# A change to a kernel

A Trainium2 kernel in raw Bass. Each change is traced through the code before it is run; then its result is given, and at the end why.

## The inputs

From the reference program:

~~~python
kernel_name = 'mk_flamingo_gated_d4_seqx_r4_766c80'
~~~

The reference program's inputs, by name, type and shape:

~~~text
x: float32 [4, 512, 512]
ctx_1024: float32 [4, 512, 256]
fside_BxSx2_0: float32 [4, 512, 2]
g_xattn: float32 [4]
g_ffn: float32 [4]
L0_xattn_Wq: float32 [512, 512]
L0_xattn_bq: float32 [512]
L0_xattn_Wk: float32 [256, 512]
L0_xattn_bk: float32 [512]
L0_xattn_Wv: float32 [256, 512]
L0_xattn_bv: float32 [512]
L0_xattn_Wkv_dca: float32 [256, 1024]
L0_xattn_bkv_dca: float32 [1024]
L0_xattn_qn_w: float32 [32]
L0_xattn_qn_b: float32 [32]
L0_xattn_kn_w: float32 [32]
L0_xattn_kn_b: float32 [32]
L0_xattn_kn_dca_w: float32 [32]
L0_xattn_kn_dca_b: float32 [32]
L0_xattn_Wo: float32 [512, 512]
L0_xattn_bo: float32 [512]
L0_ffn_up_weight: float32 [2048, 512]
L0_ffn_down_weight: float32 [512, 2048]
L0_ffn_up_scale: float32 [2048]
L0_ffn_down_scale: float32 [512]
L0_ffn_output_scale: float32 [1]
L1_xattn_Wq: float32 [128, 256]
L1_xattn_bq: float32 [128]
L1_xattn_Wk: float32 [128, 256]
L1_xattn_bk: float32 [128]
L1_ffn_weight: int8 [512, 512]
L1_ffn_w_scale: float32 [512, 1]
L1_ffn_bias: float32 [512]
L2_xattn_in_proj_w: float32 [512, 256]
L2_xattn_conv_w: float32 [512, 4]
L2_xattn_conv_b: float32 [512]
L2_xattn_x_proj_w: float32 [48, 512]
L2_xattn_dt_proj_w: float32 [512, 16]
L2_xattn_dt_proj_b: float32 [512]
L2_xattn_A_log: float32 [512, 16]
L2_xattn_D: float32 [512]
L2_ffn_gate_w: float32 [8, 512]
L2_ffn_w_gate: float32 [8, 512, 352]
L2_ffn_w_up: float32 [8, 512, 352]
L2_ffn_w_down: float32 [8, 352, 512]
L3_xattn_Wq: float32 [512, 512]
L3_xattn_Wkv: float32 [256, 1024]
L3_xattn_Wout: float32 [512, 512]
L3_xattn_bout: float32 [512]
L3_ffn_Wsh_up: float32 [2, 512, 256]
L3_ffn_Wsh_down: float32 [2, 256, 512]
L3_ffn_Wrt_up: float32 [16, 512, 256]
L3_ffn_Wrt_down: float32 [16, 256, 512]
L3_ffn_W_router: float32 [512, 16]
~~~

## The kernel

This version passes the check below. Parts that the changes do not touch are left out, as marked.

~~~python
from contextlib import ExitStack
import numpy as np
import concourse.bass as bass
from concourse import mybir
F32 = mybir.dt.float32
F16 = mybir.dt.float16
I8 = mybir.dt.int8
I32 = mybir.dt.int32
U32 = mybir.dt.uint32
ACT = mybir.ActivationFunctionType
ALU = mybir.AluOpType
AX = mybir.AxisListType
P = 128
B, S, D, C = 4, 512, 512, 256
T = B * S
NT = T // P
# ... lines 17 to 24 left out
    def __init__(self, engine, sem, base=0):
        self.engine, self.sem, self.base, self.n = engine, sem, base, 0
    def link(self, instruction):
        self.n += 1
        instruction.then_inc(self.sem, 1)
        self.engine.wait_ge(self.sem, self.base + self.n)
class Env:
    def __init__(self, nc, stack, ins):
        self.nc, self.ins, self.stack, self.names = nc, ins, stack, 0
        self.sems, self.live = [], ExitStack()
    def sem(self, name):
        self.names += 1
        handle = self.live.enter_context(self.nc.semaphore(f"{name}_{self.names}"))
        self.sems.append(handle)
        return handle
    def dma_sem(self, name):
        self.names += 1
        return self.stack.enter_context(self.nc.semaphore(f"{name}_{self.names}"))
# ... lines 43 to 52 left out
            def _(pool):
                for r in runs:
                    pool.sem_clear(r)
        self.live.close()
        self.sems, self.live = [], ExitStack()
    def keep(self, name, shape, dt):
        return self.stack.enter_context(self.nc.sbuf_tensor(name, shape, dt))
def tiles_of(nc, ctx, tag):
    def sb(name, shape, dt=F32):
        return ctx.enter_context(nc.sbuf_tensor(f"{tag}_{name}", shape, dt))
    def ps(name, shape, dt=F32):
        return ctx.enter_context(nc.psum_tensor(f"{tag}_{name}", shape, dt))
    return sb, ps
def at(tile, t):
    return tile[:, bass.ds(t, 1), :].rearrange("p a d -> p (a d)")
def row_of(ap, n):
    return ap.rearrange("(a n) -> a n", a=1).to_broadcast([P, n])
def setup_block(nc, env):
    env.x = env.keep("x_res", [P, NT, D], F32)
    env.ctx_hi = env.keep("ctx_hi", [P, KC, T], F16)
    env.ctx_lo = env.keep("ctx_lo", [P, KC, T], F16)
    env.th = env.keep("tanh_gates", [P, 8], F32)
    env.id32 = env.keep("ident32", [P, P], F32)
    env.id16 = env.keep("ident16", [P, P], F16)
    env.stats = env.keep("x_stats", [P, NT, 6], F32)
    env.eps5, env.eps6 = env.keep("eps5", [P, 1], F32), env.keep("eps6", [P, 1], F32)
    ins = env.ins
    with ExitStack() as ctx:
        sb, _ = tiles_of(nc, ctx, "su")
        ctx32 = sb("ctx32", [P, KC, T])
        graw = sb("graw", [P, 8])
        x_in, ctx_in, g_in = env.sem("x_in"), env.sem("ctx_in"), env.sem("gates_in")
        cleared, hi_done, done = env.sem("ident_cleared"), env.sem("ctx_hi_done"), env.sem("setup_done")
        block = ctx.enter_context(nc.Block())
        @block.sync
        def _(sp):
            sp.dma_start(ctx32[:], ins["ctx_t"].rearrange("(k p) t -> p k t", p=P)).then_inc(ctx_in, 16)
            sp.dma_start(graw[:, 0:4], row_of(ins["g_xattn"], 4)).then_inc(g_in, 16)
            sp.dma_start(graw[:, 4:8], row_of(ins["g_ffn"], 4)).then_inc(g_in, 16)
            sp.dma_start(env.x[:], ins["x"].rearrange("(t p) d -> p t d", p=P)).then_inc(x_in, 16)
            sp.wait_ge(x_in, 16)
        @block.gpsimd
        def _(pool):
            nc.gpsimd.memset(env.eps5[:], 1e-5).then_inc(done, 1)
            nc.gpsimd.memset(env.eps6[:], 1e-6).then_inc(done, 1)
            nc.gpsimd.memset(env.id32[:], 0.0).then_inc(cleared, 1)
            nc.gpsimd.memset(env.id16[:], 0.0).then_inc(cleared, 1)
            pool.wait_ge(cleared, 2)
            for m in (env.id32, env.id16):
                nc.gpsimd.affine_select(out=m[:], in_=m[:], compare_op=ALU.not_equal, fill=1.0, base=0,
                                        pattern=[[-1, P]], channel_multiplier=1).then_inc(done, 1)
        @block.scalar
        def _(act):
            act.wait_ge(g_in, 32)
            nc.scalar.activation(env.th[:], graw[:], ACT.Tanh).then_inc(done, 1)
            act.wait_ge(ctx_in, 16)
            nc.scalar.activation(env.ctx_hi[:], ctx32[:], ACT.Copy, scale=SC).then_inc(hi_done, 1)
        @block.vector
        def _(dve):
            dve.wait_ge(hi_done, 1)
            nc.vector.scalar_tensor_tensor(out=env.ctx_lo[:], in0=ctx32[:], scalar=SC, in1=env.ctx_hi[:],
                                           op0=ALU.mult, op1=ALU.subtract).then_inc(done, 1)
            dve.wait_ge(done, 6)
# ... lines 116 to 121 left out
        last = nc.vector.bn_aggr(out=agg[:, t, :], in_=env.stats[:, t, :])
# ... lines 123 to 125 left out
def norm_block(nc, env, y_hi, y_lo, rows=None, fresh=False):
    NY = 4
    with ExitStack() as ctx:
        env.count += 1
        sb, ps = tiles_of(nc, ctx, f"ln{env.count}")
# ... lines 131 to 137 left out
        block = ctx.enter_context(nc.Block())
        @block.sync
        def _(sp):
            if rows is not None:
                for t in range(NT):
                    sp.wait_ge(y_ready, t + 1)
                    sp.dma_start(rows[t * P:(t + 1) * P, :], y[:, t % NY, :]).then_inc(row_out[t % NY], 16)
                for i in range(NY):
                    sp.wait_ge(row_out[i], 16 * NT // NY)
# ... lines 147 to 185 left out
        def _(act):
            act.wait_ge(var_ready, 1)
            root(nc, rstd[:], agg[:, :, 1], env.eps5, P).then_inc(root_done, 1)
            for t in range(0, NT, 2):
                for u in range(2):
                    act.wait_ge(t_ready, t + u + 1)
# ... lines 192 to 200 stand in the diff
        sb, ps = tiles_of(nc, ctx, f"rt{env.count}")
        sem = env.sem
# ... lines 203 to 207 left out
        hot, hot2, tops = sb("hot", [P, NT, n_exp]), sb("hot2", [P, NT, n_exp]), sb("tops", [P, NT, 2])
        cs = sb("cs", [P, 1])
        both, tri, ones = sb("both", [P, NT, n_exp], F16), sb("tri", [P, P], F16), sb("ones", [P, P], F16)
# ... lines 211 to 225 stand in the diff
        shifted, exped, own = env.sem("logits_shifted"), env.sem("logits_exp"), env.sem("router_dve")
        block = ctx.enter_context(nc.Block())
# ... lines 228 to 230 left out
        def _(sp):
            sp.dma_start(w32[:], w_router.rearrange("(k p) e -> p k e", p=P)).then_inc(w_in, 16)
        @block.gpsimd
        def _(pool):
            nc.gpsimd.iota(rampi[:], pattern=[[1, n_exp]], base=0, channel_multiplier=0).then_inc(ramp_done, 1)
# ... lines 236 to 241 stand in the diff
            nc.gpsimd.affine_select(out=tri[:], in_=tri[:], compare_op=ALU.is_ge, fill=0.0, base=-1,
                                    pattern=[[1, P]], channel_multiplier=-1).then_inc(tri_done, 1)
        @block.scalar
        def _(act):
            act.wait_ge(w_in, 16)
            nc.scalar.activation(w_hi[:], w32[:], ACT.Copy, scale=SW).then_inc(hi_done, 1)
            act.wait_ge(shifted, 1)
            nc.scalar.activation(prob[:], logit[:], ACT.Exp).then_inc(exped, 1)
        @block.tensor
        def _(pe):
# ... lines 252 to 261 left out
            pe.wait_ge(hot_ready, 1)
            for out, m in ((p_rank, tri), (p_total, ones)):
# ... lines 264 to 278 stand in the diff
            dve.wait_ge(logit_done, 1)
            c.link(nc.vector.tensor_scalar(logit[:], pl[:], 1.0 / (SY * SW), None, ALU.mult))
            c.link(nc.vector.tensor_reduce(red[:], logit[:], AX.X, ALU.max))
            nc.vector.tensor_tensor(logit[:], logit[:], over_e(red[:]), ALU.subtract).then_inc(shifted, 1)
# ... lines 283 to 293 left out
            if renorm:
                c.link(nc.vector.tensor_tensor(red[:], top[:, :, 0], top[:, :, 1], ALU.add))
                c.link(nc.vector.reciprocal(inv[:], red[:]))
                for j in range(2):
                    last = nc.vector.tensor_tensor(tops[:, :, j], top[:, :, j], inv[:], ALU.mult)
# ... lines 299 to 311 stand in the diff
                c.link(nc.vector.tensor_tensor(before[:, t, :], before[:, t - 1, :], p_total[:, t - 1, :], ALU.add))
            c.link(nc.vector.tensor_tensor(need[:], before[:, NT - 1, :], p_total[:, NT - 1, :], ALU.add))
# ... lines 314 to 320 left out
            c.link(nc.vector.scalar_tensor_tensor(out=where[:], in0=base[:, 0:n_exp].unsqueeze(1).to_broadcast(
                [P, NT, n_exp]), scalar=float(SLOTS), in1=where[:], op0=ALU.mult, op1=ALU.add))
# ... lines 323 to 331 stand in the diff
            c.link(nc.vector.scalar_tensor_tensor(out=slotf[:], in0=tile[:], scalar=-float(P), in1=slotf[:],
                                                  op0=ALU.mult, op1=ALU.add))
            def spread(v, n):
                return v.rearrange("p t j -> p (t j)").unsqueeze(2).to_broadcast([P, 2 * NT, n])
            c.link(nc.vector.tensor_tensor(hot_p[:], ramp_pf[:].unsqueeze(1).to_broadcast([P, 2 * NT, P]),
# ... lines 337 to 345 stand in the diff
                                                      op0=ALU.is_ge, op1=ALU.add))
# ... lines 347 to 353 stand in the diff
    chunks = [min(P, inner - i) for i in range(0, inner, P)]
    NC = len(chunks)
# ... lines 356 to 358 left out
    TB = T // 512
    with ExitStack() as ctx:
        env.count += 1
        sb, ps = tiles_of(nc, ctx, f"ex{env.count}")
# ... lines 363 to 375 left out
        po = [ps(f"po{i}", [P, D]) for i in range(TPB)]
# ... lines 377 to 380 left out
        dn_done, acc_done, own = env.sem("down_done"), env.sem("acc_done"), env.sem("expert_dve")
        block = ctx.enter_context(nc.Block())
# ... lines 383 to 419 left out
        def _(pool):
            nc.gpsimd.memset(acc[:], 0.0).then_inc(acc0, 1)
# ... lines 422 to 524 left out
        def _(dve):
# ... lines 526 to 556 left out
            def add(e, tb, final):
                for j in range(TPB):
                    t = tb * TPB + j
                    r = (e * SPE + tb) * TPB + j
                    dve.wait_ge(dn_done, r + 1)
# ... lines 562 to 572 left out
            def expert(e, w, ahead):
                final = not ahead
# ... lines 575 to 584 left out
            if n_exp > 2:
                with dve.Fori(0, n_exp // EPI - 1) as i:
                    e = i * EPI
                    expert(e, 0, True)
# ... lines 589 to 596 stand in the diff
    chunks = [min(P, inner - i) for i in range(0, inner, P)]
    NC, full, rest = len(chunks), inner // P, inner % P
    n_dn = 2 if rest else 1
    smid = {"silu": 64.0, "gelu": 256.0}[kind]
# ... lines 601 to 607 stand in the diff
        up32, dn32 = sb("up32", [P, 2, n_up, KD, inner]), sb("dn32", [P, 2, NC, D])
        up16 = [sb(f"up16{h}", [P, 2, n_up, KD, inner], F16) for h in "hl"]
        dn16 = [sb(f"dn16{h}", [P, 2, NC, D], F16) for h in "hl"]
        cur, g = sb("cur", [P, 2, HS], I32), sb("g", [P, 2, HS, D])
        y16 = [sb(f"y16{h}", [P, 2, KD, SLOTS], F16) for h in "hl"]
        mid = sb("mid", [P, 2, SLOTS])
# ... lines 614 to 642 stand in the diff
        def down_pieces(t, w):
            return [t[:, w, 0:full, :]] + ([t[0:rest, w, full, :]] if rest else [])
        @block.sync
        def _(sp):
            def load(s, w, reuse):
                if reuse:
                    sp.wait_ge(up_ready, n_up * (s - 1))
                    sp.sem_inc(load_go, 1)
                    sp.wait_ge(dn_ready, n_dn * (s - 1))
                    sp.sem_inc(load_go, 1)
# ... lines 653 to 659 left out
                if rest:
                    sp.dma_start(dn32[0:rest, w, full, :],
                                 w_down[bass.ds(e, 1), full * P:inner, :].rearrange("e p n -> p (e n)")
                                 ).then_inc(dn_in[w], 16)
# ... lines 664 to 685 stand in the diff
                if reuse:
                    pool.wait_ge(g_T, s - 1)
                    pool.sem_inc(g_go, 1)
                nc.gpsimd.tensor_copy(cur[:, w, :], step_token[:, bass.ds(s * HS, HS)]).then_inc(cur_done, 1)
                pool.wait_ge(cur_done, s + 1)
                pool.sem_inc(g_go, 1)
# ... lines 692 to 721 stand in the diff
                pe.wait_ge(g_in[w], 16 * turns(s, w))
                if reuse:
# ... lines 724 to 745 left out
            def down(s, w, first):
                pe.wait_ge(dn_ready, n_dn * (s + 1))
                pe.wait_ge(lo_done, NC * (s + 1))
                for h in range(HS):
                    if not first:
                        pe.wait_ge(o_done, HS * (s - 1) + h + 1)
# ... lines 752 to 758 left out
                    last.then_inc(dn_done, 1)
            def step(s, w, first, early, last):
                if not last:
                    transposes(s + 1, 1 - w, True)
                up(s, w, first)
                if not first:
# ... lines 765 to 771 stand in the diff
                act.wait_ge(g_T, s + 1)
                if reuse:
# ... lines 774 to 776 left out
            def up_high(s, w, j, reuse):
                act.wait_ge(up_in[w], 8 * n_up * turns(s, w))
                if reuse:
                    act.wait_ge(up_done, NC * (s - 1))
                nc.scalar.activation(up16[0][:, w, j, :, :], up32[:, w, j, :, :], ACT.Copy, scale=SW).then_inc(up_hi, 1)
            def down_high(s, w, reuse):
                act.wait_ge(dn_in[w], 8 * n_dn * turns(s, w))
                if reuse:
                    act.wait_ge(dn_done, HS * (s - 1))
                for a, b in zip(down_pieces(dn16[0], w), down_pieces(dn32, w)):
                    nc.scalar.activation(a, b, ACT.Copy, scale=SW).then_inc(dn_hi, 1)
            def chunk(s, w, c, first, early):
# ... lines 789 to 797 left out
                if not early:
# ... lines 799 to 808 stand in the diff
                for c in range(NC):
                    chunk(s, w, c, first, early)
                    if not last and c < n_up:
                        up_high(s + 1, 1 - w, c, not first)
                if not first:
                    results(s - 1, 1 - w)
                if not last:
                    down_high(s + 1, 1 - w, not first)
            y_high(0, 0, False)
            for j in range(n_up):
# ... lines 819 to 825 stand in the diff
                dve.wait_ge(yh_done, s + 1)
                nc.vector.scalar_tensor_tensor(out=y16[1][:, w, :, :], in0=pT[:],
                                               scalar=SY, in1=y16[0][:, w, :, :], op0=ALU.mult, op1=ALU.subtract).then_inc(yl_done, 1)
# ... lines 829 to 833 left out
            def down_low(s, w):
                for i, (a, b, c) in enumerate(zip(*(down_pieces(t, w) for t in (dn16[1], dn32, dn16[0])))):
                    dve.wait_ge(dn_hi, n_dn * s + i + 1)
                    nc.vector.scalar_tensor_tensor(out=a, in0=b, scalar=SW, in1=c, op0=ALU.mult,
                                                   op1=ALU.subtract).then_inc(dn_ready, 1)
# ... lines 839 to 848 left out
            def step(s, w, first, early, last):
                if not last:
                    y_low(s + 1, 1 - w)
                for c in range(NC):
                    chunk(s, w, c)
                    if not last and c < n_up:
                        up_low(s + 1, 1 - w, c)
                if not last:
                    down_low(s + 1, 1 - w)
            y_low(0, 0)
            for j in range(n_up):
# ... lines 860 to 886 stand in the diff
        env.count += 1
        y_hi = ctx.enter_context(nc.sbuf_tensor(f"y_hi{env.count}", [P, KD, T], F16))
        y_lo = ctx.enter_context(nc.sbuf_tensor(f"y_lo{env.count}", [P, KD, T], F16))
        rows = nc.dram_tensor(f"normalised{index}", (T, D), F32, kind="Internal").ap()
# ... lines 891 to 911 stand in the diff
    TAIL = P if rope else P - 16
    ins = env.ins
# ... lines 914 to 916 left out
    with ExitStack() as ctx:
        env.count += 1
        sb, _ = tiles_of(nc, ctx, f"aw{env.count}")
        stage = {key: sb(f"st_{key}", [P, kk, D]) for key, _, kk in jobs}
        mean = sb("mean", [P, KD, D // 16])
        rows = sb("rows", [w["nb"], D])
# ... lines 923 to 925 left out
        sem = env.sem
        w_in = {key: sem(f"w_in_{key}") for key, _, _ in jobs}
        rows_in, small_in, rows_out = sem("bias_rows_in"), sem("small_in"), sem("bias_rows_out")
# ... lines 929 to 936 left out
        block = ctx.enter_context(nc.Block())
# ... lines 938 to 960 left out
        def _(pool):
            ch = Chain(pool, pown)
            g = nc.gpsimd
            if not rope:
                mask = w["mask"]
                ch.link(g.memset(mask[:], 1.0))
                ch.link(g.affine_select(out=mask[:, 0:1], in_=mask[:, 0:1], compare_op=ALU.is_ge, fill=0.0,
                                        base=TAIL - 1, pattern=[[0, 1]], channel_multiplier=-1))
                ch.link(g.affine_select(out=mask[:, 1:2], in_=mask[:, 1:2], compare_op=ALU.is_ge, fill=0.0,
                                        base=-TAIL, pattern=[[0, 1]], channel_multiplier=1))
# ... lines 971 to 986 left out
            if not rope:
                g.affine_select(out=crow[:, 2, :], in_=crow[:, 2, :], compare_op=ALU.is_ge, fill=0.0,
                                base=TAIL - 1, pattern=[[-1, P]], channel_multiplier=0)
                g.affine_select(out=crow[:, 3, :], in_=crow[:, 3, :], compare_op=ALU.is_ge, fill=0.0,
                                base=-TAIL, pattern=[[1, P]], channel_multiplier=0)
# ... lines 992 to 1114 left out
        last = nc.tensor.matmul(out, row, bias, start=(n == 0), stop=(n == total - 1))
# ... lines 1116 to 1128 left out
        sb, ps = tiles_of(nc, ctx, f"ap{env.count}")
# ... lines 1130 to 1140 left out
        slot, before, used = [], [], {}
# ... lines 1142 to 1146 left out
        sem = env.sem
# ... lines 1148 to 1159 left out
        block = ctx.enter_context(nc.Block())
# ... lines 1161 to 1458 left out
        sb, ps = tiles_of(nc, ctx, f"ac{env.count}")
# ... lines 1460 to 1477 left out
        psS, psM, po, px = ps("S", [P, 4, S]), ps("M", [P, 2, S]), ps("o", [P, S]), ps("x", [P, S])
        psT = px[:].rearrange("p (j q) -> p j q", q=P)
        t4 = px[:].rearrange("p (j h c) -> p j h c", h=GH, c=VC)
        sem = env.sem
# ... lines 1482 to 1493 left out
        block = ctx.enter_context(nc.Block())
# ... lines 1495 to 1507 left out
        ring, use = {}, []
# ... lines 1509 to 1557 left out
            def spread(b):
                if b:
                    pool.wait_ge(v_in[0], 16 * b)
                if b >= 2:
                    pool.wait_ge(pv_done, (b - 1) * UB)
                ch.link(g.tensor_copy(V[b % 2][:, :, :, 0:HD], Vc[:].rearrange("p j (h d) -> p j h d", d=HD)))
                g.sem_inc(v_ready, 1)
# ... lines 1565 to 1871 left out
        sb, ps = tiles_of(nc, ctx, f"ao{env.count}")
# ... lines 1873 to 1875 left out
        sem = env.sem
        a_in = [sem(f"a_in{b}") for b in range(B)]
        at_T, ah_done, al_done, wo_done, x_done = sem("attn_T"), sem("attn_hi"), sem("attn_lo"), sem("wo"), sem("x_done")
        block = ctx.enter_context(nc.Block())
        @block.sync
        def _(sp):
            for b in range(B):
                sp.dma_start(A[:, b], w["a_d"][b]).then_inc(a_in[b], 16)
# ... lines 1884 to 1905 left out
        def _(act):
            for t in range(NT):
                act.wait_ge(at_T, t + 1)
                if t >= NA:
                    act.wait_ge(wo_done, t - NA + 1)
                nc.scalar.activation(a16[:, t % NA, 0], pt[t % NA][:], ACT.Copy, scale=SA).then_inc(ah_done, 1)
# ... lines 1912 to 1930 left out
    ins = env.ins
# ... lines 1932 to 1938 left out
            return nc.dram_tensor(f"{name}{index}", shape, dt, kind="Internal").ap()
# ... lines 1940 to 1990 left out
    ins = env.ins
    th = env.th[:, 4:5]
    HS, NE = 256, 8
    NC = HS // P
    TB = NT // TPB
    NS = TB * NE
    SM = 4.0
    env.y1_stack, env.taps_stack = ExitStack(), ExitStack()
    env.y1 = [env.y1_stack.enter_context(nc.sbuf_tensor(f"y1_{h}", [P, KD, T], F16)) for h in "hl"]
    env.taps = [env.taps_stack.enter_context(nc.sbuf_tensor(f"taps_{h}", [P, TAPS, KC, D], F16, side="right"))
                for h in "hl"]
# ... lines 2002 to 2005 left out
        sb, ps = tiles_of(nc, ctx, f"f0{env.count}")
# ... lines 2007 to 2018 left out
        po = [ps(f"o{i}", [P, D]) for i in range(TPB)]
        py, pz = ps("yt", [P, KD, P]), ps("zt", [P, KD, P])
        sem = env.sem
# ... lines 2022 to 2028 left out
        dn_done, acc_done, o_read, x_done = sem("down_done"), sem("acc_done"), sem("out_read"), sem("x_done")
        block = ctx.enter_context(nc.Block())
# ... lines 2031 to 2049 left out
        def _(pool):
            pool.wait_ge(tap_in, 32)
            nc.gpsimd.tensor_scalar(cw[:], cw[:], SW, None, ALU.mult).then_inc(cw_done, 1)
            pool.wait_ge(cw_done, 1)
            for j in range(TAPS):
                if j:
                    pool.wait_ge(tap_lo, j)
                nc.gpsimd.tensor_tensor(tap[:], in32[:], cw[:, j:j + 1, :].to_broadcast([P, KC, D]), ALU.mult
                                        ).then_inc(tap_ready, 1)
                pool.wait_ge(tap_ready, j + 1)
                pool.wait_ge(tap_hi, j + 1)
                nc.gpsimd.tensor_tensor(tap_l[:, j, :, :], tap[:], tap_h[:, j, :, :], ALU.subtract).then_inc(tap_lo, 1)
# ... lines 2062 to 2274 left out
    ins = env.ins
# ... lines 2276 to 2278 left out
        sb, ps = tiles_of(nc, ctx, f"x1{env.count}")
# ... lines 2280 to 2286 left out
        pq, pe_, pt, po = ps("q", [P, 2, S]), ps("e", [P, 2, S]), ps("t", [P, 2, 4, P]), ps("o", [P, 2, S])
        sem = env.sem
# ... lines 2289 to 2291 left out
        t_done, th_done, tl_done, o_done, x_done = sem("att_T"), sem("att_hi"), sem("att_lo"), sem("out"), sem("x_done")
        block = ctx.enter_context(nc.Block())
        LAG = TPB + 2
        @block.sync
        def _(sp):
            for i, n in enumerate(("Wq1", "Wk1")):
                sp.dma_start(w32[:, i, :, :], ins[n].rearrange("(k p) d -> p k d", p=P)).then_inc(w_in, 16)
            for i, n in enumerate(("bq1", "bk1")):
                sp.dma_start(bias[:, i:i + 1], ins[n]).then_inc(w_in, 16)
# ... lines 2301 to 2440 left out
    ins = env.ins
    BIG = 12582912.0
    R, NS = 16, 16
# ... lines 2444 to 2447 left out
    env.ssm = ExitStack()
# ... lines 2449 to 2452 left out
    env.ssm_tiles = (u, delta, du, bc)
    with ExitStack() as ctx:
        env.count += 1
        sb, ps = tiles_of(nc, ctx, f"f1{env.count}")
# ... lines 2457 to 2462 left out
        o32, o16 = sb("o32", [P, 2, D]), sb("o16", [P, 2, D], F16)
# ... lines 2464 to 2468 left out
        po = [ps(f"o{i}", [P, D]) for i in range(2)]
        pu = [ps(f"u{i}", [P, S]) for i in range(2)]
        px, pd = ps("x", [P, S]), ps("d", [P, 2, S])
        sem = env.sem
        w_in, c_in, w_done, own = sem("w_in"), sem("consts_in"), sem("w_done"), sem("f1_dve")
        var_ready, root_done = sem("variances"), sem("roots")
        q_ready, t_done, t_ev, o_done = sem("q_ready"), sem("q_T"), sem("q_T_ev"), sem("out")
        scaled, biased, x_done = sem("scaled"), sem("biased"), sem("x_done")
# ... lines 2477 to 2481 left out
        block = ctx.enter_context(nc.Block())
# ... lines 2483 to 2490 left out
        def _(sp):
            sp.dma_start(cb[:], ins["conv_b_t"]).then_inc(cb_in, 16)
            sp.dma_start(w8.rearrange("p (k n) -> p k n", k=KD), ins["weight1"].rearrange("(k p) n -> p k n", p=P)
                         ).then_inc(w_in, 16)
            sp.dma_start(ws[:], row_of(ins["w_scale1"], D)).then_inc(c_in, 16)
            sp.dma_start(bias[:], row_of(ins["bias1"], D)).then_inc(c_in, 16)
            sp.dma_start(xp[:], ins["x_proj"].rearrange("(k p) r -> p k r", p=P)).then_inc(s_in, 16)
            for tile, n in ((dtw, "dt_w"), (dtb, "dt_b_t"), (dd, "D_t")):
                sp.dma_start(tile[:], ins[n]).then_inc(s_in, 16)
# ... lines 2500 to 2768 left out
def ssm_scan_block(nc, env, u, delta, du, bc):
    NS, R = 16, 16
    W = 2
    NP = KD // W
    NG = B * NP
    NU = NG * NS
    RB, RH, RC = 2, 3, 3
    LAG = 4
    with ExitStack() as ctx:
        env.count += 1
        sb, ps = tiles_of(nc, ctx, f"sc{env.count}")
# ... lines 2780 to 2784 left out
        h, hc, cs = sb("h", [P, RH, W, S]), sb("hc", [P, RC, W, S]), sb("cs", [P, 2, S])
        yt = sb("yt", [P, W, S])
        py = ps("y", [P, W, S])
        pb, pc, dA = ps("b", [P, S]), ps("c", [P, S]), ps("dA", [P, 2, W, S])
        sem = env.sem
# ... lines 2790 to 2793 left out
        y_ev, yg_done, yt_done, x_done = (sem(n) for n in ("y_ev", "y_gated", "y_T", "x_done"))
        block = ctx.enter_context(nc.Block())
# ... lines 2796 to 2802 left out
        def _(sp):
            sp.dma_start(A[:], env.ins["A_log_t"].rearrange("(c p) n -> p c n", p=P)).then_inc(a_in, 16)
# ... lines 2805 to 2878 left out
        def _(act):
# ... lines 2880 to 2883 left out
            def gates(b):
# ... lines 2885 to 2911 left out
        def _(dve):
# ... lines 2913 to 2936 left out
            def update(gp):
# ... lines 2938 to 2944 left out
                last.then_inc(x_done, 1)
# ... lines 2946 to 2963 left out
            update(NG - 1)
# ... lines 2965 to 2983 stand in the diff
            {"xattn0": layer_xattn0, "ffn0": layer_ffn0, "xattn1": layer_xattn1,
# ... lines 2985 to 2991 stand in the diff
    HS = 256
# ... lines 2993 to 3033 left out
    arrays, ins = {}, {}
    for name, a in laid_out(inputs).items():
        arrays[f"in_{name}"] = a
        ins[name] = nc.dram_tensor(f"in_{name}", a.shape, mybir.dt.from_np(a.dtype), kind="ExternalInput").ap()
# ... lines 3038 to 3041 left out
~~~

## The check

Each version is built for the chip and then run in the instruction-level simulator with its race detector on. The run must end, and the outputs must be finite and agree with the reference within bounds. A version can fail by a data race, a semaphore race, a deadlock, NaN or inf, wrong values, a read of memory that it has not written, or a refusal by the build. The simulator fills memory that was never written with NaN and refuses most reads of bytes that still belong to an earlier tile.

## Change 1, to the kernel above

~~~diff
--- before.py
+++ after.py
@@ -192,9 +192,11 @@
                     nc.scalar.activation(y_hi[:, :, (t + u) * P:(t + u + 1) * P], yt[u][:], ACT.Copy,
                                          scale=SY).then_inc(hi_ready, 1)
 SLOTS = 256
+HALVES = SLOTS // P
+GATE_LOW = 2048.0
 ROUND = 12582912.0
 def router_block(nc, env, y_hi, y_lo, w_router, n_exp, coef, routing, th, down_scale, renorm, shared):
-    gates, slot, step_expert, step_token = routing
+    step_expert, step_token, step_row, step_gate = routing
     NS = step_expert.shape[1]
     with ExitStack() as ctx:
         env.count += 1
@@ -211,15 +213,19 @@
         before, where = sb("before", [P, NT, n_exp]), sb("where", [P, NT, n_exp])
         need, base = sb("need", [P, n_exp]), sb("base", [P, n_exp + 1])
         slotf, tile = sb("slotf", [P, NT, 2]), sb("tile", [P, NT, 2])
+        top_h, top_l, rest = sb("top_h", [P, NT, 2], F16), sb("top_l", [P, NT, 2], F16), sb("rest", [P, NT, 2])
+        trash, trashf = sb("trash", [P, NS, HALVES], I32), sb("trashf", [P, 2 * NS])
+        rowf, pad = sb("rowf", [P, 2 * NS]), sb("pad", [P, 2 * NS])
         stepi, stepf, owner = sb("stepi", [P, NS], I32), sb("stepf", [P, NS]), sb("owner", [P, NS])
         token, ramp_p = sb("token", [P, NT], I32), sb("ramp_p", [P, P], I32)
         tokenf, ramp_pf = sb("tokenf", [P, NT]), sb("ramp_pf", [P, P])
         hot_p = sb("hot_p", [P, NT * 2, P], F16)
         hot_h = sb("hot_h", [P, NT * 2, 2 * NS], F16)
+        hot_t, hot_g = sb("hot_t", [P, NT * 2, 2 * NS], F16), sb("hot_g", [P, NT * 2, 2, 2 * NS], F16)
         p_rank, p_total = ps("rank", [P, NT, n_exp]), ps("total", [P, NT, n_exp])
-        p_token = ps("slot_token", [P, 2 * NS])
+        p_token, p_gate = ps("slot_token", [P, 2, 2 * NS]), ps("slot_gate", [P, 2, 2 * NS])
         tri_clear, tri_done, hot_ready, counted = sem("tri_clear"), sem("tri"), sem("one_hots"), sem("counted")
-        placed, inverted = sem("places"), sem("inverted")
+        placed, inverted, gates_placed, gates_inverted = sem("places"), sem("inverted"), sem("gate_places"), sem("gates_inv")
         pl = ps("logits", [P, NT, n_exp])
         w_in, hi_done, w_done = env.sem("router_in"), env.sem("router_hi"), env.sem("router_split")
         ramp_done, logit_done = env.sem("ramp"), env.sem("logits")
@@ -236,6 +242,7 @@
             nc.gpsimd.iota(stepi[:], pattern=[[1, NS]], base=0, channel_multiplier=0).then_inc(ramp_done, 1)
             nc.gpsimd.iota(token[:], pattern=[[P, NT]], base=0, channel_multiplier=1).then_inc(ramp_done, 1)
             nc.gpsimd.iota(ramp_p[:], pattern=[[1, P]], base=0, channel_multiplier=0).then_inc(ramp_done, 1)
+            nc.gpsimd.iota(trash[:], pattern=[[0, NS], [P, HALVES]], base=2 * T + 2, channel_multiplier=1).then_inc(ramp_done, 1)
             nc.gpsimd.memset(ones[:], 1.0).then_inc(tri_done, 1)
             nc.gpsimd.memset(tri[:], 1.0).then_inc(tri_clear, 1)
             pool.wait_ge(tri_clear, 1)
@@ -264,15 +271,23 @@
                 nc.tensor.matmul(out[:], m[:], both[:], start=True, stop=True).then_inc(counted, 1)
             pe.wait_ge(placed, 1)
             for n in range(2 * NT):
-                last = nc.tensor.matmul(p_token[:], hot_p[:, n, :], hot_h[:, n, :], start=(n == 0), stop=(n == 2 * NT - 1))
+                nc.tensor.matmul(p_token[:, 0, :], hot_p[:, n, :], hot_t[:, n, :], start=(n == 0), stop=(n == 2 * NT - 1))
+            for n in range(1, 2 * NT, 2):
+                last = nc.tensor.matmul(p_token[:, 1, :], hot_p[:, n, :], hot_h[:, n, :], start=(n == 1),
+                                        stop=(n == 2 * NT - 1))
             last.then_inc(inverted, 1)
+            pe.wait_ge(gates_placed, 1)
+            for n in range(2 * NT):
+                last = nc.tensor.matmul(p_gate[:], hot_p[:, n, :], hot_g[:, n, :, :], start=(n == 0),
+                                        stop=(n == 2 * NT - 1))
+            last.then_inc(gates_inverted, 1)
         @block.vector
         def _(dve):
             c = Chain(dve, own)
             dve.wait_ge(hi_done, 1)
             nc.vector.scalar_tensor_tensor(out=w_lo[:], in0=w32[:], scalar=SW, in1=w_hi[:], op0=ALU.mult,
                                            op1=ALU.subtract).then_inc(w_done, 1)
-            dve.wait_ge(ramp_done, 4)
+            dve.wait_ge(ramp_done, 5)
             c.link(nc.vector.tensor_copy(ramp[:], rampi[:]))
             c.link(nc.vector.tensor_scalar(cs[:], th, down_scale, None, ALU.mult))
             c.link(nc.vector.memset(coef[:], 1.0))
@@ -299,13 +314,16 @@
                     c.link(last)
             else:
                 c.link(nc.vector.tensor_copy(tops[:], top[:, :, 0:2]))
-            c.link(nc.vector.tensor_scalar(gates[:], tops[:], cs[:], None, ALU.mult))
             for j, h in enumerate((hot, hot2)):
                 c.link(nc.vector.tensor_tensor(h[:], ramp[:].unsqueeze(1).to_broadcast([P, NT, n_exp]),
                                                over_e(idxf[:, :, j]), ALU.is_equal))
             nc.vector.tensor_tensor(both[:], hot[:], hot2[:], ALU.add).then_inc(hot_ready, 1)
             c.link(nc.vector.tensor_scalar(coef[:], coef[:], cs[:], None, ALU.mult))
             c.link(nc.vector.tensor_copy(stepf[:], stepi[:]))
+            c.link(nc.vector.tensor_copy(top_h[:], tops[:]))
+            c.link(nc.vector.tensor_tensor(rest[:], tops[:], top_h[:], ALU.subtract))
+            c.link(nc.vector.tensor_scalar(top_l[:], rest[:], GATE_LOW, None, ALU.mult))
+            c.link(nc.vector.tensor_copy(trashf[:], trash[:].rearrange("p s h -> p (s h)")))
             dve.wait_ge(counted, 2)
             c.link(nc.vector.memset(before[:, 0, :], 0.0))
             for t in range(1, NT):
@@ -323,9 +341,8 @@
             for j, h in enumerate((hot, hot2)):
                 c.link(nc.vector.tensor_tensor(h[:], h[:], where[:], ALU.mult))
                 c.link(nc.vector.tensor_reduce(slotf[:, :, j], h[:], AX.X, ALU.add))
-            c.link(nc.vector.tensor_copy(slot[:], slotf[:]))
-            for i in (tokenf, token), (ramp_pf, ramp_p):
-                c.link(nc.vector.tensor_copy(i[0][:], i[1][:]))
+            c.link(nc.vector.tensor_scalar(tokenf[:], token[:], 1.0, None, ALU.add))
+            c.link(nc.vector.tensor_copy(ramp_pf[:], ramp_p[:]))
             c.link(nc.vector.tensor_scalar(tile[:], slotf[:], 1.0 / P, -(P - 1) / 2 / P, ALU.mult, ALU.add))
             c.link(nc.vector.tensor_scalar(tile[:], tile[:], ROUND, None, ALU.add))
             c.link(nc.vector.tensor_scalar(tile[:], tile[:], -ROUND, None, ALU.add))
@@ -337,9 +354,12 @@
                                            spread(slotf[:], P), ALU.is_equal))
             c.link(nc.vector.tensor_tensor(hot_h[:], ramp_pf[:, 0:2 * NS].unsqueeze(1).to_broadcast(
                 [P, 2 * NT, 2 * NS]), spread(tile[:], 2 * NS), ALU.is_equal))
-            h4 = hot_h[:].rearrange("p (t j) h -> p t (j h)", j=2)
-            nc.vector.tensor_tensor(h4, h4, tokenf[:].unsqueeze(2).to_broadcast([P, NT, 4 * NS]), ALU.mult
-                                    ).then_inc(placed, 1)
+            nc.vector.tensor_tensor(hot_t[:].rearrange("p (t j) h -> p t (j h)", j=2),
+                                    hot_h[:].rearrange("p (t j) h -> p t (j h)", j=2),
+                                    tokenf[:].unsqueeze(2).to_broadcast([P, NT, 4 * NS]), ALU.mult).then_inc(placed, 1)
+            for i, part in enumerate((top_h, top_l)):
+                last = nc.vector.tensor_tensor(hot_g[:, :, i, :], hot_h[:], spread(part[:], 2 * NS), ALU.mult)
+            last.then_inc(gates_placed, 1)
             c.link(nc.vector.memset(owner[:], 0.0))
             for e in range(1, n_exp + 1):
                 c.link(nc.vector.scalar_tensor_tensor(out=owner[:], in0=stepf[:], scalar=base[:, e:e + 1], in1=owner[:],
@@ -347,7 +367,16 @@
             c.link(nc.vector.tensor_scalar(owner[:], owner[:], float(n_exp - 1), float(shared), ALU.min, ALU.add))
             c.link(nc.vector.tensor_copy(step_expert[:], owner[:]))
             dve.wait_ge(inverted, 1)
-            c.link(nc.vector.tensor_copy(step_token[:], p_token[:]))
+            c.link(nc.vector.tensor_scalar(step_token[:], p_token[:, 0, :], -1.0, 0.0, ALU.add, ALU.max))
+            c.link(nc.vector.scalar_tensor_tensor(out=pad[:], in0=p_token[:, 0, :], scalar=0.0, in1=trashf[:],
+                                                  op0=ALU.is_equal, op1=ALU.mult))
+            c.link(nc.vector.tensor_scalar(rowf[:], p_token[:, 0, :], 2.0, -2.0, ALU.mult, ALU.add))
+            c.link(nc.vector.tensor_tensor(rowf[:], rowf[:], p_token[:, 1, :], ALU.add))
+            c.link(nc.vector.tensor_tensor(step_row[:], rowf[:], pad[:], ALU.add))
+            dve.wait_ge(gates_inverted, 1)
+            c.link(nc.vector.tensor_scalar(pad[:], p_gate[:, 1, :], 1.0 / GATE_LOW, None, ALU.mult))
+            c.link(nc.vector.tensor_tensor(pad[:], pad[:], p_gate[:, 0, :], ALU.add))
+            c.link(nc.vector.tensor_scalar(step_gate[:], pad[:], cs[:], None, ALU.mult))
 def experts_block(nc, env, y_hi, y_lo, w_up, w_down, kind, n_exp, inner, coef):
     gated, binary = kind == "silu", kind == "sign"
     n_up = 2 if gated else 1
@@ -589,8 +618,8 @@
                     expert(e + 1, 1, True)
             expert(n_exp - 2, 0, True)
             expert(n_exp - 1, 1, False)
-def routed_block(nc, env, rows, slots_out, w_up, w_down, kind, inner, routing):
-    gates, slot, step_expert, step_token = routing
+def routed_block(nc, env, rows, pairs, w_up, w_down, kind, inner, routing, final):
+    step_expert, step_token, step_row, step_gate = routing
     NS = step_expert.shape[1]
     gated = kind == "silu"
     n_up = 2 if gated else 1
@@ -601,7 +630,7 @@
     s_up = 1.0 / (SY * SW)
     HS = SLOTS // P
     passes = [(0, 0), (1, 0), (0, 1)]
-    CT = HS
+    NBK = 4
     with ExitStack() as ctx:
         env.count += 1
         sb, ps = tiles_of(nc, ctx, f"mo{env.count}")
@@ -614,29 +643,29 @@
         sil = sb("sil", [P, 2, SLOTS]) if gated else None
         mid16 = [sb(f"mid16{h}", [P, 2, NC, SLOTS], F16) for h in "hl"]
         o32 = sb("o32", [P, 2, HS, D])
-        cur_slot = sb("cur_slot", [P, 2, CT, 2], I32)
-        back = [t[:].rearrange("p w h d -> p (w h) d").rearrange("p (j u) d -> p j u d", j=2) for t in (g, o32)]
+        cur_row, cur_gate = sb("cur_row", [P, 2, HS], I32), sb("cur_gate", [P, 2, HS])
+        back = sb("back", [P, NBK, 2, D])
         pT = ps("yT", [P, KD, SLOTS])
         pu = [ps(f"pu{i}", [P, n_up, SLOTS]) for i in range(2)]
         po = [ps(f"po{i}", [P, D]) for i in range(HS)]
         sem = env.sem
         up_in, dn_in = ([sem(f"{n}{i}") for i in range(2)] for n in ("up_in", "dn_in"))
-        g_in, back_in = ([env.dma_sem(f"{n}{i}") for i in range(2)] for n in ("rows_in", "results_in"))
+        g_in, placed_rows = ([env.dma_sem(f"{n}{i}") for i in range(2)] for n in ("rows_in", "results_out"))
         up_hi, up_ready, dn_hi, dn_ready = sem("up_hi"), sem("up_split"), sem("dn_hi"), sem("dn_split")
         cur_done, g_go, g_T, yh_done, yl_done = sem("cur"), sem("gather_go"), sem("rows_T"), sem("y_hi"), sem("y_lo")
         up_done, sil_done, mid_done, hi_done, lo_done = (sem("up_done"), sem("silu"), sem("mid"), sem("mid_hi"),
                                                          sem("mid_lo"))
-        dn_done, o_done, stored, all_stored = sem("down_done"), sem("out_done"), [sem("out0"), sem("out1")], sem("stored")
-        slot_done, added = sem("slot_cur"), sem("x_added")
-        add_own, load_go = sem("add_dve"), sem("load_go")
+        dn_done, o_done, row_done, gate_done = sem("down_done"), sem("out_done"), sem("row_cur"), sem("gate_cur")
+        back_in, pair_done, x_done, x_out = [sem(f"back_in{i}") for i in range(NBK)], sem("pair"), sem("x_done"), sem("x_out")
+        load_go, act_go = sem("load_go"), sem("act_go")
         block = ctx.enter_context(nc.Block())
         def run_steps(engine, step):
-            for s in range(2):
-                step(s, s, s < 1, s < 2, False)
-            with engine.Fori(1, NS // 2 - 1) as i:
+            for s in range(4):
+                step(s, s % 2, s < 1, s < 2, False)
+            with engine.Fori(2, (NS - 2) // 2) as i:
                 step(i * 2, 0, False, False, False)
                 step(i * 2 + 1, 1, False, False, False)
-            for s in (NS - 2, NS - 1):
+            for s in range((NS - 2) // 2 * 2, NS):
                 step(s, s % 2, False, False, s == NS - 1)
         def turns(s, w):
             return s + (2 - w)
@@ -664,22 +693,24 @@
             def step(s, w, first, early, last):
                 if not (isinstance(s, int) and s + 2 >= NS):
                     load(s + 2, w, True)
-                if not first:
-                    store(s - 1, 1 - w)
-            def store(s, w):
-                sp.wait_ge(o_done, HS * (s + 1))
-                sp.sem_inc(load_go, 1)
-                sp.dma_start(slots_out[bass.ds(s * SLOTS, SLOTS), :].rearrange("(h p) d -> p h d", p=P),
-                             o32[:, w, :, :]).then_inc(stored[w], 16)
-            for w in range(2):
-                sp.sem_inc(stored[w], 16)
             load(0, 0, False)
             load(1, 1, False)
             run_steps(sp, step)
-            store(NS - 1, 1)
-            sp.wait_ge(stored[0], 16 * (NS // 2 + 1))
-            sp.wait_ge(stored[1], 16 * (NS // 2 + 1))
-            sp.sem_inc(all_stored, 1)
+            for w in range(2):
+                sp.wait_ge(placed_rows[w], 16 * HS * ((NS + 1 - w) // 2))
+            def fetch(t):
+                sp.dma_start(back[:, t % NBK, :, :], pairs[2 * t * P:2 * (t + 1) * P, :].rearrange("(p j) d -> p j d", j=2)
+                             ).then_inc(back_in[t % NBK], 16)
+            for t in range(NBK):
+                fetch(t)
+            for t in range(NT):
+                sp.wait_ge(x_done, t + 1)
+                if t + NBK < NT:
+                    fetch(t + NBK)
+                if final:
+                    sp.dma_start(env.out[t * P:(t + 1) * P, :], env.x[:, t, :]).then_inc(x_out, 16)
+            if final:
+                sp.wait_ge(x_out, 16 * NT)
         @block.gpsimd
         def _(pool):
             def gather(s, w, reuse):
@@ -692,30 +723,28 @@
                 for h in range(HS):
                     pool.indirect_dma_start(g[:, w, h, :], None, rows, bass.IndirectOffsetOnAxis(cur[:, w, h:h + 1], 0)
                                             ).then_inc(g_in[w], 16)
+            def place_rows(s, w):
+                if not (isinstance(s, int) and s < 2):
+                    pool.wait_ge(placed_rows[w], 8 * HS * (turns(s, w) - 2))
+                    pool.sem_inc(g_go, 1)
+                nc.gpsimd.tensor_copy(cur_row[:, w, :], step_row[:, bass.ds(s * HS, HS)]).then_inc(row_done, 1)
+                pool.wait_ge(row_done, s + 1)
+                pool.sem_inc(g_go, 1)
+                pool.wait_ge(o_done, HS * (s + 1))
+                pool.sem_inc(g_go, 1)
+                for h in range(HS):
+                    pool.indirect_dma_start(pairs, bass.IndirectOffsetOnAxis(cur_row[:, w, h:h + 1], 0), o32[:, w, h, :], None).then_inc(placed_rows[w], 16)
             def step(s, w, first, early, last):
-                if not last:
-                    gather(s + 1, 1 - w, not first)
+                if not (isinstance(s, int) and s + 2 >= NS):
+                    gather(s + 2, w, True)
+                if not first:
+                    place_rows(s - 1, 1 - w)
             gather(0, 0, False)
+            gather(1, 1, False)
             run_steps(pool, step)
-            pool.wait_ge(all_stored, 1)
-            def fetch(i, v, reuse):
-                if reuse:
-                    pool.wait_ge(added, (2 * i + v - 1) * CT)
-                    pool.sem_inc(g_go, 1)
-                nc.gpsimd.tensor_copy(cur_slot[:, v, :, :], slot[:, bass.ds((2 * i + v) * CT, CT), :]
-                                      ).then_inc(slot_done, 1)
-                pool.wait_ge(slot_done, 2 * i + v + 1)
-                pool.sem_inc(g_go, 1)
-                for u in range(CT):
-                    for j in range(2):
-                        pool.indirect_dma_start(back[v][:, j, u, :], None, slots_out,
-                                                bass.IndirectOffsetOnAxis(cur_slot[:, v, u, j:j + 1], 0)
-                                                ).then_inc(back_in[v], 16)
-            for v in range(2):
-                fetch(0, v, False)
-            with pool.Fori(1, NT // (2 * CT)) as i:
-                for v in range(2):
-                    fetch(i, v, True)
+            place_rows(NS - 1, (NS - 1) % 2)
+            for w in range(2):
+                pool.wait_ge(placed_rows[w], 16 * HS * ((NS + 1 - w) // 2))
         @block.tensor
         def _(pe):
             def transposes(s, w, reuse):
@@ -765,7 +794,7 @@
                     down(s - 1, 1 - w, early)
             transposes(0, 0, False)
             run_steps(pe, step)
-            down(NS - 1, 1, False)
+            down(NS - 1, (NS - 1) % 2, False)
         @block.scalar
         def _(act):
             def y_high(s, w, reuse):
@@ -799,10 +828,15 @@
                     act.wait_ge(dn_done, HS * (s - 1))
                 nc.scalar.activation(mid16[0][0:n, w, c, :], mid[0:n, q, :], ACT.Copy, scale=smid).then_inc(hi_done, 1)
             def results(s, w):
-                act.wait_ge(stored[w], 8 * turns(s, w))
+                if not (isinstance(s, int) and s < 2):
+                    act.wait_ge(placed_rows[w], 8 * HS * (turns(s, w) - 2))
+                    act.sem_inc(act_go, 1)
+                nc.scalar.activation(cur_gate[:, w, :], step_gate[:, bass.ds(s * HS, HS)], ACT.Copy).then_inc(gate_done, 1)
+                act.wait_ge(gate_done, s + 1)
+                act.sem_inc(act_go, 1)
                 for h in range(HS):
                     act.wait_ge(dn_done, HS * s + h + 1)
-                    nc.scalar.activation(o32[:, w, h, :], po[h][:], ACT.Copy).then_inc(o_done, 1)
+                    nc.scalar.activation(o32[:, w, h, :], po[h][:], ACT.Copy, scale=cur_gate[:, w, h:h + 1]).then_inc(o_done, 1)
             def step(s, w, first, early, last):
                 if not last:
                     y_high(s + 1, 1 - w, not first)
@@ -819,7 +853,7 @@
                 up_high(0, 0, j, False)
             down_high(0, 0, False)
             run_steps(act, step)
-            results(NS - 1, 1)
+            results(NS - 1, (NS - 1) % 2)
         @block.vector
         def _(dve):
             def y_low(s, w):
@@ -860,27 +894,15 @@
                 up_low(0, 0, j)
             down_low(0, 0)
             run_steps(dve, step)
-            with dve.Fori(0, NT // (2 * CT)) as i:
-                for v in range(2):
-                    dve.wait_ge(back_in[v], (i + 1) * (16 * 2 * CT))
-                    for n in range(3):
-                        for u in range(CT):
-                            t = (2 * i + v) * CT + u
-                            a, b = back[v][:, 0, u, :], back[v][:, 1, u, :]
-                            if n == 0:
-                                nc.vector.tensor_scalar(a, a, gates[:, bass.ds(t, 1), 0], None, ALU.mult
-                                                        ).then_inc(add_own, 1)
-                                continue
-                            dve.wait_ge(add_own, (2 * i + v) * (2 * CT) + (n - 1) * CT + u + 1)
-                            if n == 1:
-                                nc.vector.scalar_tensor_tensor(out=a, in0=b, scalar=gates[:, bass.ds(t, 1), 1], in1=a,
-                                                               op0=ALU.mult, op1=ALU.add).then_inc(add_own, 1)
-                            else:
-                                nc.vector.tensor_tensor(at(env.x, t), at(env.x, t), a, ALU.add).then_inc(added, 1)
-                    for u in range(CT):
-                        t = (2 * i + v) * CT + u
-                        dve.wait_ge(added, t + 1)
-                        nc.vector.bn_stats(out=at(env.stats, t), in_=at(env.x, t))
+            for t in range(NT):
+                dve.wait_ge(back_in[t % NBK], 16 * (t // NBK + 1))
+                a, b = back[:, t % NBK, 0, :], back[:, t % NBK, 1, :]
+                nc.vector.tensor_tensor(a, a, b, ALU.add).then_inc(pair_done, 1)
+                dve.wait_ge(pair_done, t + 1)
+                nc.vector.tensor_tensor(env.x[:, t, :], env.x[:, t, :], a, ALU.add).then_inc(x_done, 1)
+                if not final:
+                    dve.wait_ge(x_done, t + 1)
+                    nc.vector.bn_stats(out=env.stats[:, t, :], in_=env.x[:, t, :])
 def layer_ffn(nc, env, index):
     ins = env.ins
     with ExitStack() as ctx:
@@ -891,21 +913,22 @@
         norm_block(nc, env, y_hi, y_lo, rows, fresh=index == 2)
         th = env.th[:, 4 + index:5 + index]
         n_exp, shared = (8, 0) if index == 2 else (16, 2)
-        NS = 2 * T // SLOTS + n_exp
+        NS = (2 * T + n_exp * (SLOTS - 1)) // SLOTS
         smid = 64.0 if index == 2 else 256.0
         def keep(name, shape, dt):
             return ctx.enter_context(nc.sbuf_tensor(f"{name}{env.count}", shape, dt))
         coef = keep("coef", [P, NT, max(shared, 1)], F32)
-        routing = (keep("gates", [P, NT, 2], F32), keep("slot", [P, NT, 2], I32), keep("step_expert", [P, NS], I32),
-                   keep("step_token", [P, 2 * NS], I32))
-        slots_out = nc.dram_tensor(f"slot_results{index}", (NS * SLOTS, D), F32, kind="Internal").ap()
+        routing = (keep("step_expert", [P, NS], I32), keep("step_token", [P, 2 * NS], I32), keep("step_row", [P, 2 * NS], I32),
+                   keep("step_gate", [P, 2 * NS], F32))
+        final = index == 3
+        pairs = nc.dram_tensor(f"result_pairs{index}", (2 * T + SLOTS, D), F32, kind="Internal").ap()
         router = ins["gate_w_t"] if index == 2 else ins["W_router"]
         router_block(nc, env, y_hi, y_lo, router, n_exp, coef, routing, th, 1.0 / (smid * SW), index == 2, shared)
         if index == 2:
-            routed_block(nc, env, rows, slots_out, [ins["w_gate"], ins["w_up"]], ins["w_down"], "silu", 352, routing)
+            routed_block(nc, env, rows, pairs, [ins["w_gate"], ins["w_up"]], ins["w_down"], "silu", 352, routing, final)
         else:
             experts_block(nc, env, y_hi, y_lo, [ins["exp_up"]], ins["exp_down"], "gelu", shared, 256, coef)
-            routed_block(nc, env, rows, slots_out, [ins["exp_up"]], ins["exp_down"], "gelu", 256, routing)
+            routed_block(nc, env, rows, pairs, [ins["exp_up"]], ins["exp_down"], "gelu", 256, routing, final)
 def attention_weights_block(nc, env, w, rope):
     H, HD = (32, 16) if rope else (16, 32)
     SQK, SM, SA = 64.0, 256.0, 64.0
@@ -2965,19 +2988,11 @@
 def layer_xattn2(nc, env):
     ssm_scan_block(nc, env, *env.ssm_tiles)
     env.ssm.close()
-def store_block(nc, env, out):
-    with ExitStack() as ctx:
-        stored = env.sem("out_stored")
-        block = ctx.enter_context(nc.Block())
-        @block.sync
-        def _(sp):
-            sp.dma_start(out.rearrange("(t p) d -> p t d", p=P), env.x[:]).then_inc(stored, 16)
-            sp.wait_ge(stored, 16)
 LAYERS = ("xattn0", "ffn0", "xattn1", "ffn1", "xattn2", "ffn2", "xattn3", "ffn3")
 def build_program(nc, ins, out, layers=LAYERS):
     with ExitStack() as stack:
         env = Env(nc, stack, ins)
-        env.count = 0
+        env.count, env.out = 0, out
         nc.disable_value_cache = True
         setup_block(nc, env)
         for name in layers:
@@ -2985,7 +3000,6 @@
              "ffn1": layer_ffn1, "xattn2": layer_xattn2, "ffn2": lambda n, e: layer_ffn(n, e, 2),
              "xattn3": layer_xattn3, "ffn3": lambda n, e: layer_ffn(n, e, 3)}[name](nc, env)
             env.recycle()
-        store_block(nc, env, out)
 def laid_out(v):
     a = {k: np.asarray(x) for k, x in v.items()}
     t = np.ascontiguousarray
~~~

### Trace

1. Hunks in order.
 - Router tiles: adds `top_h/top_l/rest`, `trash/trashf`, `rowf/pad`, `hot_t`, `hot_g`, widens `p_token`, adds `p_gate` and two semaphores.
 - Pool: one more iota; DVE waits `ramp_done` 5.
 - PE: two groups into `p_token`, one into `p_gate`.
 - DVE: gate split, `step_row`, `step_gate`.
 - Routed block: `cur_row`, `cur_gate`, `back`, `placed_rows`; `run_steps` handles odd NS; the slot store becomes `place_rows`, an indirect scatter into DRAM `pairs`; results are scaled by the gate.
 - Tail: `fetch` of pairs, add, `bn_stats` or store to `env.out`.
 - Layer: new NS, `pairs` of 2T+256 rows; `store_block` goes.

2. Is NS large enough? For 8 experts (4096+2040)//256 = 23; for 16, (4096+4080)//256 = 31. The sum of ceil(n/256) cannot exceed these. `2*NS` is 46 or 62, below the 128 of `ramp_pf`. Closed.

3. Does `run_steps` cover every step? NS=23: 0..3, then Fori(2,10) gives 4..19, then 20, 21, 22. NS=31: 0..3, 4..27, 28..30. The last step is 22 or 30, w=0, as in `(NS - 1) % 2`. Loads of s+2 stop when s+2 reaches NS. Closed.

4. Are row numbers exact? `tokenf` is token+1, at most 2048, exact in fp16. `rowf` = 2(token+1)-2+j. An empty slot gives 0, so -2 plus trash 4098+p+128h, which is 4096..4351. `pairs` has 4352 rows, so no access leaves it. `step_token` is clamped at 0.

5. Do the groups in `p_token` spoil each other? The second group starts with n=1 after the first has stopped. The Trainium skill (PSUM) says a first matmul clears bits, not data, so column 0's sums stay. Closed.

6. May PE write `p_gate` while DVE reads `p_token`? After `inverted`, DVE reads `p_token`; `gates_placed` does not depend on that read, so the two overlap. The tensors are small (368 or 496 bytes each). If the allocator packs several into a bank they would collide; separate banks are harmless. The printed lines do not show the placement, so this stays a possibility only. Five banks, with no other printed psum tile in that block, fit in eight.

7. Is `hot_g` complete at `gates_placed`? The increment hangs on the second of two DVE writes; the skill calls the VectorE queue strict FIFO, and `top_h`, `top_l`, `hot_h` were all linked before. `tops` is linked before `top_h` is cast. Closed. PSUM operands: each new DVE instruction reads at most one of them.

8. Space in the routed block at inner 352: residents x 32768, ctx 16384, y_hi/y_lo 32768, small about 1900. Tiles: up 45056, dn 24576, g 8192, y16 8192, mid and sil 4096, mid16 6144, o32 8192, back 16384, together 120832. The total is about 204700 bytes against about 212992 usable. It fits.

9. Gather timing: `gather(s + 2, w, True)` waits `g_T` ≥ s+1, the transposes of step s, which frees both `g[:, w]` and `cur[:, w]`. PE does those transposes in its step s-1. Pool then waits `o_done` 2s for `place_rows(s-1)`; ACT produces it in step s, needing only gathers already issued. No cycle appears.

10. Reuse of `o32` and `cur_gate`: `results(s, w)` waits `8 * HS * (turns - 2)`. For s=2, w=0 that is 32, the two DMAs of step 0; s=3, w=1 gives 32; s=20 gives 320, ten steps of 32. A later DMA cannot feed this wait, since step s's own scatter needs `o_done` from it. End: w=0 needs 32·12=384, w=1 32·11=352 at NS=23. All match.

11. `activation(..., ACT.Copy, scale=cur_gate[...])`: a per-partition fp32 pointer scale is legal by the ScalarE page; `gate_done` s+1 orders the write before it.

12. Tail: SP waits both `placed_rows` totals before `fetch`. Tile 0 waits `back_in[0]` 16, tile 4 waits 32, tile 15 waits `back_in[3]` 64. `fetch(t+4)` follows `x_done` t+1, after `back` was last read. Rows 2tP+2p+j match token tP+p. The store follows `x_done`, and SP waits 256. Closed.

13. Do two scatters write the same DRAM bytes? Real rows 2·token+j are unique. Trash rows are 4096+p+128h: the pattern `[[0, NS], [P, HALVES]]` has step 0 over NS, so every step shares the same 256 rows. The h=0 and h=1 DMAs of one step are disjoint; consecutive steps are not.

14. Is step s's scatter ordered before step s+1's? `place_rows(s+1, 1-w)` waits `placed_rows[1-w]`, which covers step s-1, then `row_done`, then `o_done` 2(s+2). `results(s+1)` also waits only for s-1. For s=20 and 21, pool waits 320 on `placed_rows[1]` before 21 and nothing on `placed_rows[0]` for step 20. So step 20's writes may be in flight when step 21's issue.

15. Does sharing the pool queue order them? The skill's DMA page says that two DMAs through one engine or queue are not ordered in their writes, and only the completion semaphore is. So no.

16. Do two neighbouring steps both hold empty slots? With 16 experts and 4096 entries, about half a step per expert is padding, so roughly 24 of 31 steps are used; the rest at the end are wholly empty and all write rows 4096..4351. Experts of one step each, partly filled, do the same. The overlap is practically certain on the data, though the bytes are never read.

17. Weighing: counts, rows, reuse and tail hold. The remaining fault is the unordered write-write overlap on trash rows of `pairs`, with a shared PSUM bank as a second possibility. The forecast is a data race, tempered because a detector may not follow the rows of an indirect write.

Verdict before the run: it fails with a data race (chance of passing: 47 in 100).

### Result

The version failed with a data race.

~~~text
RaceCondition: Single-core race (core 0)
WRITE(result_pairs2) without proper synchronization with prior op WRITE(result_pairs2) that updates results_out0_241 to 320, but this WRITE only waited on results_out0_241 >= 288 since its last clear or decrement (1 increments before that are not counted). Both are SDMA packets (numbered per (queue, engine) ring, over the whole run, in the order their producers registered them): prior is packet #106 on SWDGE queue 0 (qPoolDynamic) engine 0; current is packet #110 on SWDGE queue 0 (qPoolDynamic) engine 0: same ring (engine 0), but no packet from #106 up to (not including) #110 carries DMB or WB [cut]
Prior Instruction I-16346 :  PL DMACopy out=[dt.float32@result_pairs2_set:[[512, 4352], [1, 512]]] in=[dt.float32@mo13_o32_set+512:[[2048, 128], [1, 512]], dt.int32@mo13_cur_row_set+1:[[4, 128], [1, 1]], R[Pool_last_index_16344]] queue=qPoolDynamic mode=Copy oob_is_err=True cce_op=AluOpType.bypass single_packet=False ant_dge_precooked=False  update:S[results_out0_241]+=16
Current Instruction I-16372 :  PL DMACopy out=[dt.float32@result_pairs2_set:[[512, 4352], [1, 512]]] in=[dt.float32@mo13_o32_set+1536:[[2048, 128], [1, 512]], dt.int32@mo13_cur_row_set+3:[[4, 128], [1, 1]], R[Pool_last_index_16370]] queue=qPoolDynamic mode=Copy oob_is_err=True cce_op=AluOpType.bypass single_packet=False ant_dge_precooked=False  update:S[results_out1_242]+=16
~~~

## Trying a fix

Step 13 found it, with step 14: waits of 288 and count 320 on `results_out0_241` make the prior WRITE step 18, `cur_row` +1, and the current one step 19, +3. Both h=1 scatters name the same trash rows of `result_pairs2`. Each step needs its own.

~~~diff
--- before.py
+++ after.py
@@ -243,5 +243,5 @@
             nc.gpsimd.iota(token[:], pattern=[[P, NT]], base=0, channel_multiplier=1).then_inc(ramp_done, 1)
             nc.gpsimd.iota(ramp_p[:], pattern=[[1, P]], base=0, channel_multiplier=0).then_inc(ramp_done, 1)
-            nc.gpsimd.iota(trash[:], pattern=[[0, NS], [P, HALVES]], base=2 * T + 2, channel_multiplier=1).then_inc(ramp_done, 1)
+            nc.gpsimd.iota(trash[:], pattern=[[SLOTS, NS], [P, HALVES]], base=2 * T + 2, channel_multiplier=1).then_inc(ramp_done, 1)
             nc.gpsimd.memset(ones[:], 1.0).then_inc(tri_done, 1)
             nc.gpsimd.memset(tri[:], 1.0).then_inc(tri_clear, 1)
@@ -922,5 +922,5 @@
                    keep("step_gate", [P, 2 * NS], F32))
         final = index == 3
-        pairs = nc.dram_tensor(f"result_pairs{index}", (2 * T + SLOTS, D), F32, kind="Internal").ap()
+        pairs = nc.dram_tensor(f"result_pairs{index}", (2 * T + NS * SLOTS, D), F32, kind="Internal").ap()
         router = ins["gate_w_t"] if index == 2 else ins["W_router"]
         router_block(nc, env, y_hi, y_lo, router, n_exp, coef, routing, th, 1.0 / (smid * SW), index == 2, shared)
~~~

An empty slot now goes to row 4096+256s+128h+p, unique over steps, halves and partitions. The largest is 9983 or 12031, inside 9984 or 12032 rows and exact in fp32. No wait or SBUF size changes. The detector seems to follow actual rows, since it passed the step's disjoint h=0 and h=1 scatters. The tail, the second routed layer and a shared PSUM bank there remain unproven, so a hidden fault is possible, but a pass is likelier. Chance of passing: 84 in 100.

The patched version passed the check.

The run confirms that separate trash rows remove the report with every wait unchanged, and that no further fault shows in either routed layer in the simulator; it was not run on a chip. The patch cures the overlap in memory and keeps neighbouring steps' scatters free to overlap. It gives up only DRAM: `pairs` grows from 4352 rows to 9984 or 12032. Neither hunk was tested alone.

## Why change 1 failed

The deciding rule is that one queue or ring does not order two DMAs' writes; the Trainium skill (DMA page) says so. Before the change each step stored its own `SLOTS` rows of `slots_out`, so two stores in flight never named the same bytes and needed no order between them.

On a chip the shared rows are never read, because `fetch` stops at row 4095; only the checker objects (not run).

The trace in hindsight. The trace's forecast was right. Steps 13 to 15 hold and decided it: the shared rows, the missing wait on the neighbouring step's semaphore, and the unordered queue. Step 16's estimate of used steps is a guess made for 16 experts; the race came in the 8-expert layer. The two runs settle step 17's doubt: the patched version has the same waits and passes with distinct rows, so the detector follows the rows of an indirect write. The second possibility, PE writing `p_gate` while DVE reads `p_token` (step 6), rested on an unprinted placement; the patched version has the same lines and drew no report in the simulator, which settles nothing about a chip.

To carry over. When a scatter sends padding entries to dump rows, check that DMAs which may be in flight together never name the same row, since a shared queue does not order their writes and this checker flags the overlap even in rows nobody reads.
